# Graph network: edge messages summed per node, gated update, two relational layers

A Trainium2 kernel in raw Bass, and a series of changes to it. Each change is traced through the code, then its result is given.

The kernel first forms source rows `u` on the PE, drains them through ACT and stores them to HBM, while 20 windows of one-hot matmuls count edges. The pool then gathers `u` rows for each of 79 edge tiles into the slots of `gat`; the DVE adds the PE's attribute products in `add_rows`, ACT and DVE split the rectified rows into `rhi` and `rlo`, and the PE sums them per node with the one-hots in `oh`, four edge tiles to a unit. After the units the PE and ACT walk `jobs.list`: transposes, gate products, composed weights and two relational layers, each job in one of eight PSUM banks. Large parts of X, `x_sb` and `x1` serve several phases in turn, and counting semaphores such as `pre_ready`, `sums_done` and `bank_full` order the hand-overs.

## The inputs

The reference program's inputs, by name, type and shape:

~~~text
x: float32 [625, 512]
src: int32 [10000]
dst: int32 [10000]
edge_attr_128: float32 [10000, 128]
edge_type_2: int32 [10000]
L0_gnn_W1: float32 [512, 640]
L0_gnn_b1: float32 [512]
L0_gnn_W2: float32 [512, 512]
L0_gnn_b2: float32 [512]
L0_gnn_W_ih: float32 [1536, 512]
L0_gnn_W_hh: float32 [1536, 512]
L0_gnn_b_ih: float32 [1536]
L0_gnn_b_hh: float32 [1536]
L0_gnn_gamma: float32 [512]
L0_gnn_beta: float32 [512]
L0_gnn_run_mean: float32 [512]
L0_gnn_run_var: float32 [512]
L1_gnn_basis1: float32 [30, 512, 512]
L1_gnn_att1: float32 [2, 30]
L1_gnn_gate_w1: float32 [2, 512, 1]
L1_gnn_root1: float32 [512, 512]
L1_gnn_bias1: float32 [512]
L1_gnn_basis2: float32 [30, 512, 512]
L1_gnn_att2: float32 [2, 30]
L1_gnn_gate_w2: float32 [2, 512, 1]
L1_gnn_root2: float32 [512, 512]
L1_gnn_bias2: float32 [512]
~~~

## The kernel

This version passes the check below. Parts that the changes do not touch are left out, as marked.

~~~python
from contextlib import ExitStack
import numpy as np
import concourse.bass as bass
from concourse import mybir
from concourse.alu_op_type import AluOpType as ALU
ACT = mybir.ActivationFunctionType
AX = mybir.AxisListType
F32 = mybir.dt.float32
F32R = mybir.dt.float32r
F16 = mybir.dt.float16
BF16 = mybir.dt.bfloat16
I32 = mybir.dt.int32
P = 128
N = 625
NT = 5
NP = NT * P
E = 10000
ET = 80
H = 512
KT = H // P
ED = 128
BASES = 30
REL = 2
UNIT = 4
UNITS = ET // UNIT
FILLED = -(-E // P)
BEFORE = NT + UNITS + 1
EA_BANKS = (5, 7, 6, 6)
EARLY = 3
WIN = 32
WINS = NP // WIN
FOLD = P // WIN
SPAN = REL * NP // FOLD
REACH = 5
SLOT = P + SPAN + 2
RING = 2 * REACH
EARLY_AT = (4, 8, 13)
ATTRIBUTES_AT = (15, 16, 17)
SPLITS = 3
HOT_BY_DVE = 2
SPLIT_AT = (11, 13, 15)
SOURCE_AT = {1: (1, 2), 2: (3, 6), 3: (7, 10), 4: (11, 12)}
SOURCE_DONE = {2: (0, 1), 6: (2,), 10: (3,), 12: (4,)}
QTR = 4
GROUP = 16
BLK = 8
OVER = BASES - GROUP
ROWS = 8
CONSTS = 4
WT = H // (BLK * ROWS)
HALF = NP // 2
RN = REL * NP
EXACT = 4096
PACK = 8
GPACK = 128
BN_EPS = 1e-5
LN_EPS = 1e-5
W_AFTER_M = ((1, 3), (0, 2))
W_AFTER_OUT = (0, 2)
W_SPLIT_AT = {("z", 1): (0, 1), ("z", 3): (0, 0), ("out", 0, 3): (1, 1), ("out", 0, 4): (1, 0)}
PICKS = 4
PICK_GATE = {"r": 0, "z": 1, "in": 2, "hn": 3}
PICK_SOURCE, PICK_LAYER = 0, (1, 2)
SLOTS = 2
APART = 2
GATHERS = 2 * UNIT + 2
R_BY_ACT = (0, 2)
R_BY_DVE = (1, 3, 4)
PARTS = (("WihT", 0), ("WhhT", 0), ("WhhT", 2), ("WihT", 2), ("WihT", 1), ("WhhT", 1))
def plan_jobs():
    composed = [("w", layer, tile) for layer in range(2) for tile in range(WT)][EARLY:]
    jobs = []
    def compose():
        if composed:
            jobs.append((composed.pop(0), "A"))
# ... lines 76 to 94 left out
            compose()
        if n >= 2:
            jobs.append((("xT", 0, n - 2), "V"))
    for layer in range(2):
        for r in (1, 0):
            for n in range(NT):
                if (layer, r, n) == (0, 1, NT - 3):
                    jobs += [(("xT", 0, n + 1), "V"), (("xT", 0, n + 2), "V")]
                jobs.append((("M", layer, n, r), "V"))
                if layer == 0 and (r, n) in W_AFTER_M:
                    compose()
        for n in range(NT):
            jobs.append((("out", layer, n), "AV"[layer]))
            if layer == 0:
                if n >= 1:
                    jobs.append((("xT", 1, n - 1), "V"))
                if n in W_AFTER_OUT:
                    compose()
        if layer == 0:
            jobs.append((("xT", 1, NT - 1), "V"))
    return jobs
class Jobs:
    def __init__(self):
        self.list = plan_jobs()
# ... lines 119 to 126 left out
    def bank(self, name):
        return (self.at[name] + 7) % 8
def gnn_kernel(nc, t):
    jobs = Jobs()
    ctx = ExitStack()
    with ctx:
        def sb(name, shape, dt=F32):
            return ctx.enter_context(nc.sbuf_tensor(name, shape, dt))
        def sem(name):
            return ctx.enter_context(nc.semaphore(name))
        x_sb = sb("x_sb", [P, NT, H])
        with nc.sbuf_tensor("xT", [P, KT, NP], F32) as xT:
# ... lines 139 to 141 left out
        with nc.sbuf_tensor("RT_lo", [P, KT, NP], F32R) as RT_lo:
            pass
        x1 = sb("x1", [P, NT, H])
        with nc.sbuf_tensor("CT", [P, NT, RN], F32) as CT:
# ... lines 146 to 148 left out
        with nc.sbuf_tensor("R", [P, NT * H], F32) as R:
            pass
        xT_lo = sb("xT_lo", [P, KT, NP], F32R)
        with nc.sbuf_tensor("RT", [P, KT, NP], F32) as RT:
            pass
        xT_hi = sb("xT_hi", [P, KT, NP], F32R)
        with nc.sbuf_tensor("W2T", [P, KT, H], F32) as W2T:
            pass
        root_lo = sb("root_lo", [P, KT, H], F32R)
        with nc.sbuf_tensor("bn", [P, 2, H], F32) as bn:
            pass
        bn_r = sb("bn_r", [P, 2, H], F32R)
        with nc.sbuf_tensor("ev", [P, 2, H], F32) as ev:
            pass
        ev_r = sb("ev_r", [P, 2, H], F32R)
        with nc.sbuf_tensor("X", [P, 14 * 1024], F32) as X:
            pass
        with (nc.sbuf_tensor("x_kept", [P, 4608], F32),
              nc.sbuf_tensor("rhi", [P, 2, UNIT, H], F32R) as rhi,
              nc.sbuf_tensor("rlo", [P, 2, UNIT, H], F32R) as rlo,
              nc.sbuf_tensor("oh", [P, 2, UNIT, P], F32R) as oh):
            pass
        with (nc.sbuf_tensor("x_low", [P, 3072], F32),
              nc.sbuf_tensor("oh_next", [P, UNIT, P], F32R) as oh_next):
# ... lines 173 to 177 left out
        with nc.sbuf_tensor("bn_rows", [P, KT, H], F32) as bn_rows:
            pass
        with nc.sbuf_tensor("basis_apart", [P, QTR * 2 * H], F32) as basis_apart:
# ... lines 181 to 184 left out
        with nc.sbuf_tensor("iota", [P, RN], F16) as iota:
# ... lines 186 to 234 left out
        sel = sb("sel", [P, 2, 4, 32])
        gate = sb("gate", [P, 2, 2 * NT])
        stat = sb("stat", [P, 2, 6])
        mv = sb("mv", [P, 2, 2])
        sd = sb("sd", [P, 2, 2])
        epst = sb("epst", [P, 1])
        ones = sb("ones", [P, 1])
        ps = ctx.enter_context(nc.psum_tensor("ps", [P, 8, 512], F32))
        flat = ps[:].rearrange("p b n -> p (b n)")
        eaT = X[:, 0:1024].rearrange("p (s n) -> p s n", s=2)
        ea_hi, ea_lo = (xT_hi[:].rearrange("p k n -> p (k n)")[:, at:at + 2 * H].rearrange("p (s n) -> p s n", s=2)
                        for at in (H // 2, H // 2 + 2 * H))
        W1b_hi, W1b_lo = (xT_lo[:].rearrange("p k n -> p (k n)")[:, at:at + H] for at in (H, 2 * H))
        gat = [X[:, 1024 + s * H:1024 + (s + 1) * H] for s in range(UNIT)] + [x_sb[:, s] for s in range(UNIT)]
        gat += [X[:, 4096:4608], x_sb[:, UNIT]]
        pre = x1[:, 0:UNIT]
        W1bT = X[:, 4096:4608]
        W1aT = X[:, 4608:6656].rearrange("p (k n) -> p k n", k=KT)
        u_sb = X[:, 6656:9216].rearrange("p (k n) -> p k n", k=NT)
        hot = X[:, 9216:9216 + (RING + 1) * SLOT // 2].bitcast(BF16).rearrange("p (s n) -> p s n", s=RING + 1)
        pattern = X[:, 14160:14224].bitcast(F16)
        codef = X[:, 14224:14304]
        win_cnt = X[:, 14304:14304 + WINS]
        fold = X[:, 14160:14160 + WIN]
        far = X[:, 3584:3584 + (UNIT - HOT_BY_DVE) * P].rearrange("p (s n) -> p s n", n=P)
        early_ev = [ev[:, 0], ev[:, 1], R[:, 0:H]]
        drowf = X[0:ET, 14032:14160]
        def k_rows(at):
            return at.rearrange("p (k n) -> p k n", k=KT)
        part_at = (0, 4096, 8192, None, 0, 4096)
        part_raw = [bn_rows[:] if at is None else k_rows(X[:, at:at + KT * H]) for at in part_at]
# ... lines 266 to 343 left out
        u_drained = sem("u_drained")
        ea_done = sem("ea_done")
        pre_ready = sem("pre_ready")
        hi_ready = sem("hi_ready")
        lo_ready = sem("lo_ready")
        oh_ready = sem("oh_ready")
        far_ready = sem("far_ready")
        hot_by_act = sem("hot_by_act")
        next_ready = sem("next_ready")
        next_free = sem("next_free")
        sums_done = sem("sums_done")
        var_ready = sem("var_ready")
        std_ready = sem("std_ready")
        r_by_act = sem("r_by_act")
# ... lines 358 to 371 left out
        def filled(u):
            return min(UNIT, FILLED - u * UNIT)
        def drained_by(eng, name):
            e, n = jobs.drains[name]
            eng.wait_ge(drained[e], n)
        def full(eng, name):
            eng.wait_ge(bank_full, jobs.at[name] + 1)
        def basis_rows(layer, tile, group):
            blocks = t["basis"][layer].rearrange("b (c w n) o -> (b c) w (n o)", c=BLK, w=WT)
            return blocks[group * OVER * BLK:group * OVER * BLK + P, tile]
        def load_basis(eng, c):
# ... lines 383 to 394 left out
            eng.dma_start(basis[:, c % SLOTS].rearrange("p g s o -> p (g s o)"),
                         basis_rows(layer, tile, group)).then_inc(basis_in[c % SLOTS], 16)
        def windows(eng, tile):
            v = eng.value_load(wins[0:1, tile:tile + 1], min_val=0, max_val=PACK * PACK * (NT + 1) * UNITS)
            first = (v % PACK).with_bounds(min_val=0, max_val=NT - 1)
            end = (v // PACK % PACK).with_bounds(min_val=1, max_val=NT)
            return [first, end, v // (PACK * PACK)]
        def window_span(eng, w):
            v = eng.value_load(gspan[0:1, 0, w:w + 1], min_val=0, max_val=GPACK * GPACK)
            return (v % GPACK).with_bounds(min_val=0, max_val=ET - REACH), (v // GPACK).with_bounds(min_val=0, max_val=ET)
        def extras(eng, w):
            return eng.value_load(gspan[0:1, 1, w:w + 1], min_val=0, max_val=2 * GPACK + WINS * ET)
        block = ctx.enter_context(nc.Block())
        @block.sync
        def _(sp):
# ... lines 410 to 423 left out
            sp.wait_ge(bn_clear, 1)
            sp.dma_start(rows, t["rows"].broadcast_to([36, H])).then_inc(rows_in, 16)
            def load_gate_rows(layer):
                for r in range(REL):
                    src = t["gw"][layer][:, r].rearrange("a (k n) -> a k n", k=KT)
                    sp.dma_start(gate_rows[layer][r], src.broadcast_to([P, KT, P])).then_inc(gate_in[layer], 16)
            def store_sources(n):
                sp.wait_ge(u_drained, n + 1)
                sp.dma_start(t["u"][n * P:(n + 1) * P, :], u_sb[:, n]).then_inc(u_out, 16)
            def load_attributes(it):
                for s in range(2):
                    if it >= 1:
                        sp.wait_ge(ea_ready, 2 * (it - 1) + s + 1)
                    sp.dma_start(eaT[:, s], t["eaT"][:, it * (2 * UNIT * P) + s * H:it * (2 * UNIT * P) + (s + 1) * H]
                                 ).then_inc(ea_in[s], 16)
# ... lines 439 to 452 left out
            for half in range(SLOTS):
                rows_of_half = basis_rows(0, EARLY, half).rearrange("p (g n) -> p g n", g=4)
                slot = basis[:, half].rearrange("p g s o -> p g (s o)")
                for g in range(4):
# ... lines 457 to 459 left out
                    else:
                        sp.dma_start(bn_rows[:, g], t["bn"][g].broadcast_to([P, H])).then_inc(const_in, 16)
                    sp.dma_start(slot[:, g], rows_of_half[:, g]).then_inc(basis_in[half], 16)
            def load_part(i):
                which, q = PARTS[i]
                sp.dma_start(part_raw[i], t[which][:, :, q * H:(q + 1) * H]).then_inc(part_in[i], 16)
            nb = SLOTS * (EARLY + 1)
            for name, _ in jobs.list:
                if name[0] == "w":
# ... lines 469 to 473 left out
                    if (layer, tile) == (0, EARLY):
                        sp.wait_ge(sums_done, UNITS + 2)
                        for i in range(3):
                            load_part(i)
                        sp.dma_start(x_sb[:], t["x"]).then_inc(x_in, 16)
                    drained_by(sp, name)
                    sp.dma_start(t["w"][layer][tile][:, 0], ev[:, tile % 2]).then_inc(w_out[tile % 2], 16)
# ... lines 481 to 501 left out
            sp.wait_ge(u_out, 16 * NT)
        @block.gpsimd
        def _(pool):
            nc.gpsimd.memset(bn_r[:].bitcast(F32), 0.0).then_inc(bn_clear, 1)
            pool.wait_ge(idx_in, 64)
            pool.wait_ge(u_out, 16 * NT)
            pool.wait_ge(w1b_ready, 1)
            for e in range(FILLED):
                if e >= GATHERS:
                    pool.wait_ge(pre_ready, 4 + e - GATHERS + 1)
                nc.gpsimd.indirect_dma_start(
                    gat[e % GATHERS], None, t["u"][:, :],
                    bass.IndirectOffsetOnAxis(ap=esrc[:, e:e + 1], axis=0)).then_inc(gat_in[e % GATHERS], 16)
            def load_w(layer, r):
                src = t["w"][layer].rearrange("w (g r k c s) h o -> r k c h (w g) s o", g=4, r=REL, k=KT, c=2)
                for k in range(KT):
                    for c in range(2):
                        nc.gpsimd.dma_start(w_raw[64 * c:64 * c + 64, r, k], src[r, k, c, 0]).then_inc(w_in[r], 16)
            for layer in range(2):
                for q in range(2):
                    pool.wait_ge(w_out[q], 16 * (layer + 1) * WT // 2)
                full(pool, (("hn", NT - 1), ("M", 0, NT - 1, 0))[layer])
                for r in (1, 0):
                    load_w(layer, r)
        @block.scalar
        def _(act):
            def drain_u(n):
                act.wait_ge(u_acc, n + 1)
                nc.scalar.copy(u_sb[:, n], ps[:, 6 + n % 2]).then_inc(u_drained, 1)
# ... lines 531 to 538 left out
            nc.scalar.copy(second_two[:], picks_raw[:, 1, 0:1])
            nc.scalar.copy(bias[:], bias_raw).then_inc(bias_parts, 1)
            act.wait_ge(bias_parts, 1)
            nc.scalar.activation(bias_raw, bias_raw, ACT.Copy, scale=halves[:, 0:1]).then_inc(bias_parts, 1)
            def upper_attributes(u):
                act.wait_ge(ea_in[u % 2], 16 * (u // 2 + 1))
                act.wait_ge(ea_done, u * UNIT + UNIT)
                nc.scalar.copy(ea_hi[:, u % 2], eaT[:, u % 2]).then_inc(ea_hi_ready, 1)
# ... lines 547 to 578 left out
            w = WINS - 1
            act.wait_ge(ct_acc, WINS)
            for q in range(FOLD // 2):
                nc.scalar.copy(CT[WIN * (w % FOLD):WIN * (w % FOLD + 1), w // FOLD, q * SPAN:(q + 1) * SPAN],
                               ps[WIN * q:WIN * (q + 1), w % 3, 0:SPAN])
            nc.scalar.copy(win_cnt[0:P // 2, w:w + 1], ps[0:P // 2, w % 3, SPAN:SPAN + 1]).then_inc(last_drained, 1)
            def hot_rows(u):
                first = windows(act, u)[0]
                act.wait_ge(sums_done, u + 1)
                for s in range(HOT_BY_DVE, UNIT):
                    e = u * UNIT + s
                    ins = nc.scalar.activation(far[:, s - HOT_BY_DVE], iota[:, bass.ds(first * P, P)], ACT.Square,
                                               scale=-1.0, bias=dstf[:, e:e + 1])
                ins.then_inc(far_ready, 1)
                act.wait_ge(far_ready, u + 1)
                nc.scalar.activation(oh[:, u % 2, HOT_BY_DVE:UNIT], far, ACT.Relu, scale=-1.0,
                                     bias=ones[:, 0:1]).then_inc(hot_by_act, 1)
            act.wait_ge(wins_ready, 1)
            hot_rows(0)
            for u in range(UNITS):
                act.wait_ge(sums_done, u + 1)
                for s in range(filled(u)):
                    act.wait_ge(pre_ready, u * UNIT + s + 5)
                    into = rhi[:, u % 2, s] if s < SPLITS else pre[:, s]
                    nc.scalar.activation(into, pre[:, s], ACT.Relu).then_inc(hi_ready, 1)
                if u + 1 < UNITS:
                    hot_rows(u + 1)
                if u + 2 < UNITS:
                    upper_attributes(u + 2)
                if u == 3:
                    act.wait_ge(rows_in, 16)
                    nc.scalar.copy(b2, rows).then_inc(b2_parts, 1)
                if u == 4:
                    act.wait_ge(b2_parts, 1)
                    nc.scalar.activation(rows, rows, ACT.Copy, scale=halves[0:36, 0:1]).then_inc(b2_parts, 1)
                if u == 7:
                    act.wait_ge(b2_ready, 1)
                    act.wait_ge(w_out[0], 16 * 2)
                    nc.scalar.activation(b2_of_half[1], b2_of_half[0].bitcast(F32), ACT.Copy,
                                         scale=pick_sums[:, 1:2]).then_inc(b2_halves, 1)
                if u == 8:
                    act.wait_ge(b2_halves, 1)
                    nc.scalar.activation(b2_of_half[0], b2_of_half[0].bitcast(F32), ACT.Copy,
                                         scale=pick_sums[:, 0:1]).then_inc(b2_halves, 1)
                if UNITS - 8 <= u < UNITS - 8 + KT:
                    k = u - (UNITS - 8)
# ... lines 625 to 627 left out
            def drain_sums():
                act.wait_ge(sums_done, UNITS + 2)
                for n in R_BY_ACT:
                    nc.scalar.copy(R_v[:, n], ps[:, n]).then_inc(r_by_act, 1)
            def deviation(turn):
                act.wait_ge(x1_sum, turn + 1)
                nc.scalar.activation(sd[:, 0, 0:1], mv[:, 0, 1:2], ACT.Sqrt,
                                     bias=epst[:, 0:1]).then_inc(sd_ready, 1)
            def split_part(i):
                act.wait_ge(part_in[i], 16)
                nc.scalar.copy(part_hi[i], part_raw[i]).then_inc(part_hi_ready, 1)
            def open_gate(m):
                act.wait_ge(gate_sums, m + 1)
                nc.scalar.activation(gate[:, 0, 2 * m:2 * m + 2], gate[:, 0, 2 * m:2 * m + 2],
                                     ACT.Sigmoid).then_inc(gates_ready, 1)
            def split_w(layer, r):
                act.wait_ge(w_in[r], 16 * 2 * KT * (layer + 1))
                nc.scalar.copy(w_hi[:, r], w_raw[:, r]).then_inc(w_hi_ready, 1)
            nw = EARLY
            for name, e in jobs.list:
                kind = name[0]
                bank = ps[:, jobs.bank(name)]
                if e == "A":
# ... lines 651 to 661 left out
                    elif kind == "out":
                        ins = nc.scalar.activation(h1[:, name[2]], bank, ACT.Relu)
                    ins.then_inc(drained["A"], 1)
                if name == ("hn", 1):
                    act.wait_ge(flag_ready, 1)
# ... lines 667 to 672 left out
                if kind in ("RT", "agg", "xT", "M"):
# ... lines 674 to 683 left out
                    else:
# ... lines 685 to 688 left out
                        ins = nc.scalar.activation(Mhi[m][:, r], bank, ACT.Copy,
                                                   scale=gate[:, layer, 2 * m + r:2 * m + r + 1])
                    ins.then_inc(upper_ready, 1)
                if name == jobs.list[0][0]:
                    drain_sums()
# ... lines 694 to 697 left out
                if name == ("agg", KT - 1, 1):
                    for m in range(NT):
                        cols = slice(m * P, (m + 1) * P)
                        nc.scalar.copy(xT_hi[:, :, cols], xT[:, :, cols]).then_inc(x_hi_ready, 1)
                    act.wait_ge(var_ready, 1)
                    nc.scalar.activation(bn[:, 0], bn[:, 1], ACT.Sqrt).then_inc(std_ready, 1)
# ... lines 704 to 735 left out
        def _(dve):
            steps = [0]
            def step(ins):
                steps[0] += 1
                ins.then_inc(dve_step, 1)
                dve.wait_ge(dve_step, steps[0])
            dve.nop().then_inc(extra_ready, GPACK)
            dve.nop().then_inc(pre_ready, 4)
            dve.nop().then_inc(lo_ready, SPLITS)
            dve.nop().then_inc(hi_ready, UNIT)
            dve.nop().then_inc(next_ready, BEFORE)
            dve.memset(epst[:], LN_EPS)
            dve.memset(ones[:], 1.0)
            dve.memset(sel[:], 0.0)
            step(dve.memset(winf[:, 0:1], 0.0))
            dve.memset(hot[:, :, P + SPAN:], 1.0)
            dve.memset(zer, 0.0).then_inc(setup_ready, 1)
            dve.wait_ge(span_in, 48)
            step(dve.tensor_scalar(drow[:], drow[:], WIN.bit_length() - 1, None, ALU.arith_shift_right))
# ... lines 755 to 774 left out
            dve.tensor_reduce(ends[:, 0:1], has_first, AX.X, ALU.max)
            dve.tensor_reduce(ends[:, 1:2], has_end, AX.X, ALU.max).then_inc(ends_ready, 1)
            dve.tensor_copy(srcf[:], esrc[:])
            dve.tensor_copy(dstf[:], edst[:])
# ... lines 779 to 801 left out
            def lower_attributes(u):
                dve.wait_ge(ea_hi_ready, u + 1)
                dve.tensor_tensor(ea_lo[:, u % 2], eaT[:, u % 2], ea_hi[:, u % 2].bitcast(F32), ALU.subtract
                                  ).then_inc(ea_ready, 1)
            def hot_codes(slot, w, first, tiles):
                codes = codef[:, bass.ds(first, tiles)].rearrange("p (i n) -> p i n", n=1).broadcast_to([P, tiles, P])
                rows_of = pattern.rearrange("p (i n) -> p i n", i=1).broadcast_to([P, tiles, P])
                nc.vector.scalar_tensor_tensor(out=hot[:, slot:slot + tiles, 0:P], in0=rows_of, scalar=float(WIN * w),
                                               in1=codes, op0=ALU.add, op1=ALU.is_equal)
            def hot_keys(slot, tile):
                return dve.tensor_scalar(hot[:, slot, P:P + SPAN], iota[:, 0:SPAN], keyf[:, bass.ds(tile, 1)],
                                         None, ALU.is_equal)
            for w in range(WINS):
# ... lines 815 to 818 left out
                for i in range(REACH):
                    hot_keys((w * REACH + i) % RING, first + i).then_inc(hot_ready, 1)
                with dve.If(end > first + REACH):
                    earlier = extras(dve, w)
# ... lines 823 to 826 left out
                if w == SPLIT_AT[0] + 1:
                    dve.wait_ge(w1b_hi_ready, 1)
                    dve.tensor_tensor(W1b_lo, W1bT, W1b_hi.bitcast(F32), ALU.subtract).then_inc(w1b_ready, 1)
                if w - 1 in SPLIT_AT[1:]:
                    lower_attributes(SPLIT_AT[1:].index(w - 1))
# ... lines 832 to 837 left out
                if w == 3:
# ... lines 839 to 848 left out
                    step(dve.tensor_scalar(winp[:, 1], winp[:, 1], float(PACK), None, ALU.mult))
                    dve.tensor_tensor(wins[:], winp[:, 1], uspan[:, 0], ALU.add).then_inc(wins_ready, 1)
                if w == 2:
                    dve.tensor_reduce(pick_sums[:, 0:2], ident[:, 0:64].rearrange("p (q n) -> p q n", q=2)[:, :, 0:4],
# ... lines 853 to 857 left out
                    nc.vector.scalar_tensor_tensor(out=bias[:], in0=bias[:].bitcast(F32), scalar=halves[:, 1:2],
                                                   in1=bias_raw, op0=ALU.mult, op1=ALU.add).then_inc(bias_ready, 1)
            def add_rows(u, tiles):
                for s in tiles:
                    e = u * UNIT + s
                    dve.wait_ge(ea_done, e + 2 * UNIT + 1)
                    dve.wait_ge(gat_in[e % GATHERS], (e // GATHERS + 1) * 16)
                    if s < SPLITS:
                        dve.wait_ge(lo_ready, u * SPLITS + s + 1)
                    else:
                        dve.wait_ge(sums_done, u + 2)
                    dve.tensor_tensor(pre[:, s], ps[:, EA_BANKS[s]], gat[e % GATHERS], ALU.add
                                      ).then_inc(pre_ready, 1)
            def split(u, tiles):
                for s in tiles:
                    dve.wait_ge(hi_ready, UNIT + u * UNIT + s + 1)
                    nc.vector.scalar_tensor_tensor(
                        out=rlo[:, u % 2, s], in0=pre[:, s], scalar=0.0, in1=rhi[:, u % 2, s].bitcast(F32),
                        op0=ALU.max, op1=ALU.subtract).then_inc(lo_ready, 1)
            def one_hots(into, u, j, tiles=UNIT):
                nodes = iota[:, bass.ds(j * P, P)].rearrange("p (s n) -> p s n", s=1).broadcast_to([P, tiles, P])
                ends = dstf[:, u * UNIT:u * UNIT + tiles].rearrange(
                    "p (s n) -> p s n", n=1).broadcast_to([P, tiles, P])
                return dve.tensor_tensor(into, nodes, ends, ALU.is_equal)
            def unit(u, bounds):
                first, end, before = bounds
                dve.wait_ge(sums_done, u + 1)
                one_hots(oh[:, u % 2, 0:HOT_BY_DVE], u, first, HOT_BY_DVE).then_inc(oh_ready, 1)
                split(u, (0,))
                add_rows(u, range(UNIT - 1, filled(u)))
                split(u, range(1, SPLITS))
                ahead = windows(dve, (u + 1) % UNITS)
                if u == 6:
                    dve.tensor_reduce(fold, ident[:].rearrange("p (q d) -> p d q", q=FOLD), AX.X, ALU.add
                                      ).then_inc(fold_ready, 1)
                if u == 5:
                    dve.wait_ge(b2_parts, 2)
                    nc.vector.scalar_tensor_tensor(out=b2, in0=b2.bitcast(F32), scalar=halves[0:36, 1:2],
                                                   in1=rows, op0=ALU.mult, op1=ALU.add).then_inc(b2_ready, 1)
                with dve.If(end > first + 1):
                    with dve.Fori(first + 1, end) as j:
                        dve.wait_ge(next_free, j + before + (UNITS - u + 1))
                        one_hots(oh_next[:], u, j).then_inc(next_ready, 1)
                if u < UNITS - 1:
                    add_rows(u + 1, range(UNIT - 1))
                if u + 2 < UNITS:
                    lower_attributes(u + 2)
                return ahead
# ... lines 906 to 911 left out
            dve.tensor_copy(win_cnt[P // 2:P, w:w + 1], ps[P // 2:P, w % 3, SPAN:SPAN + 1]).then_inc(last_drained, 1)
            dve.wait_ge(wins_ready, 1)
            bounds = windows(dve, 0)
            for u in range(UNITS):
# ... lines 916 to 926 left out
            def layer_norm(rows_in, rows_out, turn, done):
                dve_bn = dve.bn_stats(stat[:, 0], rows_in)
                step(dve_bn)
                dve.bn_aggr(mv[:, 0], stat[:, 0]).then_inc(x1_sum, 1)
                dve.wait_ge(sd_ready, turn + 1)
                step(dve.reciprocal(sd[:, 0, 1:2], sd[:, 0, 0:1]))
                dve.tensor_scalar(rows_out, rows_in, mv[:, 0, 0:1], sd[:, 0, 1:2], ALU.subtract,
                                  ALU.mult).then_inc(done, 1)
            def counts_flag():
                dve.wait_ge(cnt_ready, 1)
                for q in range(2):
                    last = dve.tensor_reduce(flagf[:, q:q + 1], cnt[32 * q:32 * q + 1].bitcast(F32), AX.X, ALU.max)
                step(last)
                dve.tensor_scalar(flag[:], flagf[:, 0:1], flagf[:, 1:2], float(EXACT), ALU.max, ALU.is_ge
                                  ).then_inc(flag_ready, 1)
            def split_part(i):
                dve.wait_ge(part_hi_ready, i + 1)
                dve.tensor_tensor(part_lo[i], part_raw[i], part_hi[i].bitcast(F32), ALU.subtract
                                  ).then_inc(part_ready, 1)
            def split_w(layer, r):
                dve.wait_ge(w_hi_ready, 2 * layer + (2, 1)[r])
                dve.tensor_tensor(w_lo[:, r], w_raw[:, r], w_hi[:, r].bitcast(F32), ALU.subtract).then_inc(w_ready, 1)
            def mix(n):
                drained_by(dve, ("in", n))
# ... lines 951 to 958 left out
            def update(n):
                drained_by(dve, ("z", n))
                step(dve.tensor_tensor(x1[:, n], zed, x1[:, n], ALU.mult))
                step(dve.tensor_tensor(x1[:, n], x1[:, n], x_sb[:, n], ALU.add))
                layer_norm(x1[:, n], x1[:, n], n, x1_ready)
                dve.wait_ge(x1_ready, n + 1)
                gate_products(0, n)
            def gate_products(layer, m):
                dve.wait_ge(gate_in[layer], 16 * REL)
                for r in range(REL):
                    last = nc.vector.scalar_tensor_tensor(
                        out=dump[layer], in0=(x1, h1)[layer][:, m].rearrange("p (k n) -> p k n", k=KT),
                        scalar=1.0, in1=gate_rows[layer][r], op0=ALU.mult,
                        op1=ALU.mult, accum_out=gate[:, layer, 2 * m + r:2 * m + r + 1])
                    step(last)
                dve.nop().then_inc(gate_sums, 1)
# ... lines 975 to 1064 left out
        def _(pe):
# ... lines 1066 to 1070 left out
            def keep_clock(times):
                for _ in range(times):
                    pe.matmul(ps[:, 7], zer[:, 0:P], zer, start=True, stop=True)
# ... lines 1074 to 1085 left out
            def add_bias(bank, which, pick, start=True):
                return pe.matmul(bank, picks[:, pick:pick + 1].broadcast_to([P, P]), bias[:, which], start=start,
                                 stop=not start)
# ... lines 1089 to 1097 left out
            def source_bias(n):
                pe.wait_ge(bias_ready, 1)
                add_bias(ps[:, 6 + n % 2], 1, PICK_SOURCE, start=False).then_inc(u_acc, 1)
            def compose(bank, layer, tile, groups=(0, 1)):
                for group in groups:
                    c = 2 * (layer * WT + tile) + group
                    if c == APART:
                        pe.wait_ge(apart_in, 16)
                        held = basis_apart[:].rearrange("p (g s o) -> p g s o", g=QTR, s=2)
                    else:
                        missing = c > APART and c % SLOTS == APART % SLOTS
                        pe.wait_ge(basis_in[c % SLOTS], 16 * (c // SLOTS + 1 + 3 * (c >= SLOTS * EARLY) - missing))
                        held = basis[:, c % SLOTS]
                    for s2 in range(2):
                        s = 2 * group + s2
                        for g in range(4):
                            mm = pe.matmul(bank[32 * g:32 * g + 32], sel[:, layer, s],
                                           held[:, g, s2], start=(s == 0), stop=(s == 3),
                                           tile_position=(0, 32 * g))
                    if group == 0:
                        mm.then_inc(basis_used, 1)
                return mm
            def compose_early(i, group):
                if group == 0:
                    pe.wait_ge(sel_ready, 1)
                    if i >= 2:
                        pe.wait_ge(early_drained, i - 1)
                mm = compose(ps[:, 3 + i % 2], 0, i, (group,))
                if group == 1:
                    mm.then_inc(early_full, 1)
            keep_clock(4)
            source_rows(0, 0)
            source_rows(0, 1)
            pe.wait_ge(spans_in_sbuf, 1)
            ahead = window_span(pe, 0)
            def count_tile(bank, slot, start=False):
                return pe.matmul(bank, hot[:, slot, 0:P], hot[:, slot, P:P + SPAN + 1], start=start, stop=True,
                                 skip_group_check=True)
            def attributes(u, s):
                if s == 0:
                    pe.wait_ge(ea_ready, u + 1)
                pe.wait_ge(pre_ready, u * UNIT + s + (1, 1, 2, 4)[s])
                for i, (part, w) in enumerate(((ea_hi, W1b_hi), (ea_hi, W1b_lo), (ea_lo, W1b_hi))):
                    mm = pe.matmul(ps[:, EA_BANKS[s]], part[:, u % 2, s * P:(s + 1) * P], w,
                                   start=(i == 0), stop=(i == 2))
                mm.then_inc(ea_done, 1)
            for w in range(WINS):
                (first, end), ahead = ahead, window_span(pe, (w + 1) % WINS)
# ... lines 1146 to 1157 left out
                pe.matmul(bank[:, 0:32], zer[:, 0:P], zer[:, 0:32], start=False, stop=True,
                          skip_group_check=True).then_inc(ct_acc, 1)
                if w == 0:
                    pe.wait_ge(att_in, 32)
# ... lines 1162 to 1164 left out
                    for q in range(2):
                        mm = pe.matmul(ps[0:1, 4, q * ET:(q + 1) * ET], span7[:, q:q + 1], ident[0:ET, 0:ET],
                                       start=True, stop=True)
                    mm.then_inc(span_row, 1)
                for n, at in SOURCE_AT.items():
                    if w in at:
# ... lines 1171 to 1176 left out
                if w in ATTRIBUTES_AT:
                    if w == ATTRIBUTES_AT[0]:
                        pe.wait_ge(u_drained, NT)
                        pe.wait_ge(w1b_ready, 1)
                    attributes(0, ATTRIBUTES_AT.index(w))
            def window_sums(picked, u, j):
                into = ps[:, bass.ds(j, 1)].rearrange("p b n -> p (b n)")
                for s in range(filled(u)):
                    if s < SPLITS:
                        pe.matmul(into, picked[:, s], rhi[:, u % 2, s], start=False, stop=True, skip_group_check=True)
                        mm = pe.matmul(into, picked[:, s], rlo[:, u % 2, s], start=False, stop=True,
                                       skip_group_check=True)
                    else:
                        mm = pe.matmul(into, picked[:, s].bitcast(F32), pre[:, s], start=False,
                                       stop=True, skip_group_check=True)
                return mm
            def sums(u, span):
                first, end, before = span
                pe.wait_ge(lo_ready, (u + 1) * SPLITS + min(filled(u), SPLITS))
                pe.wait_ge(hi_ready, (u + 1) * UNIT + filled(u))
                pe.wait_ge(oh_ready, u + 1)
                pe.wait_ge(hot_by_act, u + 1)
                window_sums(oh[:, u % 2], u, first)
                with pe.If(end > first + 1):
                    with pe.Fori(first + 1, end) as j:
                        pe.wait_ge(next_ready, j + before + (UNITS - u + 1))
                        window_sums(oh_next, u, j).then_inc(next_free, 1)
                pe.matmul(ps[:, 0, 0:64], zer[:, 0:P], zer[:, 0:64], start=False, stop=True,
                          skip_group_check=True).then_inc(sums_done, 1)
            def clear_bank(n):
                pe.matmul(ps[:, n], zer[:, 0:P], zer, start=True, stop=True)
            def unit(u):
                attributes(u + 1, 0)
                attributes(u + 1, 1)
                span = windows(pe, u)
                attributes(u + 1, 2)
                if u == 0:
                    pe.wait_ge(last_drained, 2)
                    clear_bank((WINS - 1) % 3)
                sums(u, span)
                if filled(u + 1) == UNIT:
                    attributes(u + 1, UNIT - 1)
# ... lines 1219 to 1224 left out
            clear_bank((WINS - 2) % 3)
            pe.wait_ge(wins_ready, 1)
            attributes(0, UNIT - 1)
            for u in range(UNITS - 1):
                unit(u)
            bounds = windows(pe, UNITS - 1)
            pe.wait_ge(fold_ready, 1)
            pe.wait_ge(pre_ready, (UNITS - 1) * UNIT + 5)
            for w in range(WINS):
                q, d = w // (WINS // 2), w % (WINS // 2)
                mm = pe.matmul(ps[32 * q:32 * q + 4, 5, d * WIN:(d + 1) * WIN],
                               win_cnt[:, w:w + 1].broadcast_to([P, 4]), fold, start=True, stop=True,
                               tile_position=(0, 32 * q))
            mm.then_inc(cnt_full, 1)
            name = jobs.list[0][0]
            pe.wait_ge(pre_ready, FILLED + 4)
            compose(ps[:, jobs.bank(name)], name[1], name[2]).then_inc(bank_full, 1)
            sums(UNITS - 1, bounds)
            def products(bank, m, hi, lo, start=True, stop=False, lower_of=None):
                terms = [(a, w, k) for a, w in ((xT_hi, hi), (xT_hi, lo), (xT_lo, hi)) for k in range(KT)]
                for i, (a, w, k) in enumerate(terms):
                    if lower_of and i == 2 * KT:
                        drained_by(pe, lower_of)
                    mm = pe.matmul(bank, a[:, k, m * P:(m + 1) * P], w[:, k], start=(start and i == 0),
                                   stop=(stop and i == len(terms) - 1))
                return mm
            for turn, (name, _) in enumerate(jobs.list):
                kind = name[0]
                bank = ps[:, jobs.bank(name)]
# ... lines 1254 to 1266 left out
                    for k in range(KT):
                        mm = pe.transpose(bank[:, k * P:(k + 1) * P], R_v[:, name[1], k * P:(k + 1) * P],
                                          ident[:])
                elif kind == "agg":
                    _, o, h = name
                    if o == 0:
                        pe.wait_ge(upper_ready, jobs.upper[("RT", (NT // 2, NT - 1)[h])])
                    if (o, h) == (0, 0):
                        pe.wait_ge(cnt_ready, 1)
                        pe.wait_ge(b2_halves, 2)
                        pe.wait_ge(w2_ready, 1)
                    cols = slice(h * HALF, (h + 1) * HALF)
                    pe.matmul(bank[:, 0:HALF], b2_of_half[h][:, o * P:(o + 1) * P], cnt_rows, start=True, stop=False)
                    terms = [(a, w, k) for a, w in ((xT_hi, W2_hi), (RT_lo, W2_hi), (xT_hi, root_lo)) for k in range(KT)]
                    for i, (a, w, k) in enumerate(terms):
                        if o == 0 and i == KT:
                            drained_by(pe, ("RT", (NT // 2, NT - 1)[h]))
                        mm = pe.matmul(bank[:, 0:HALF], w[:, k, o * P:(o + 1) * P], a[:, k, cols],
                                       start=False, stop=(i == len(terms) - 1))
                elif kind in ("r", "z", "hn", "in"):
                    m = name[1]
                    if kind == "r" and m in (0, NT // 2):
                        drained_by(pe, ("agg", KT - 1, min(m, 1)))
# ... lines 1290 to 1311 left out
                        drained_by(pe, ("out", 0, m))
                        src = h1
                    for k in range(KT):
                        mm = pe.transpose(bank[:, k * P:(k + 1) * P], src[:, m, k * P:(k + 1) * P], ident[:])
                elif kind == "M":
                    _, layer, m, r = name
                    pe.wait_ge(upper_ready, jobs.upper[("xT", layer, m)])
                    if m == 0:
                        pe.wait_ge(w_ready, 2 * layer + (2, 1)[r])
                    mm = products(bank, m, w_hi[:, r], w_lo[:, r], stop=True, lower_of=("xT", layer, m))
                elif kind == "out":
                    _, layer, m = name
                    if m == 0:
                        pe.wait_ge(ct_rounded, NT)
                        pe.wait_ge(root_ready, layer + 1)
                    add_bias(bank, 1, PICK_LAYER[layer])
                    products(bank, m, root_hi, root_lo, start=False)
                    def sources(counts, dt):
                        for q in range(NT * REL):
# ... lines 1331 to 1333 left out
                            for half in (Mhi, Mlo):
                                last = q == NT * REL - 1 and half is Mlo
                                mm = pe.matmul(bank, counts[:, n, r * NP + m * P:r * NP + (m + 1) * P],
                                               half[n][:, r].bitcast(dt), start=False, stop=last)
                        mm.then_inc(bank_full, 1)
                    with pe.If(many < 1):
                        sources(CT_r, F32R)
                    with pe.If(many > 0):
                        sources(CT, F32)
                    continue
                mm.then_inc(bank_full, 1)
def kernel(**inputs):
    import concourse.bacc as bacc
# ... lines 1347 to 1349 left out
    def edge_columns(v, fill):
        return np.ascontiguousarray(np.concatenate([v, np.full(ET * P - E, fill, v.dtype)]).reshape(ET, P).T)
    def k_tiles(m):
        return np.ascontiguousarray(m.reshape(-1, P, m.shape[1]).transpose(1, 0, 2))
# ... lines 1354 to 1362 left out
    arrays = {
        "bias": bias,
        "halves": np.concatenate([odd, 1 - 2 * odd], axis=1).astype(f32),
        "picks": np.stack([np.ones((P, P), f32), np.tile((np.arange(P)[:, None] % 4 > 1).astype(f32), (1, P))], axis=1),
# ... lines 1367 to 1393 left out
        "iota": np.tile(np.arange(RN, dtype=np.float16), (P, 1)),
        "ident": np.eye(P, dtype=f32),
        "maskc": np.tile(np.eye(QTR, dtype=f32), (BASES, 1)),
# ... lines 1397 to 1399 left out
    t = {k[3:]: nc.dram_tensor(k, v.shape, mybir.dt.from_np(v.dtype), kind="ExternalInput").ap()
# ... lines 1401 to 1405 left out
    t["u"] = nc.dram_tensor("u_rows", (NP, H), F32, kind="Internal").ap()
    w = [nc.dram_tensor(f"w_layer{i}", (WT, P, 2, H), F32, kind="Internal").ap() for i in range(2)]
    t["w"] = w
    t["out"] = nc.dram_tensor("out_rows", (NP, H), F32, kind="ExternalOutput").ap()
# ... lines 1410 to 1413 left out
~~~

## The check

Each version is built for the chip and then run in the instruction-level simulator with its race detector on. The run must end, and the outputs must be finite and agree with the reference within bounds. A version can fail by a data race (a PSUM bank conflict among them), a semaphore race, a deadlock, NaN or inf, wrong values, a read of memory that it has not written, or a refusal by the build. The simulator fills memory that was never written with NaN and refuses most reads of bytes that still belong to an earlier tile.

## Change 1, to the kernel above

~~~diff
--- before.py
+++ after.py
@@ -63,7 +63,7 @@
 PICK_SOURCE, PICK_LAYER = 0, (1, 2)
 SLOTS = 2
 APART = 2
-GATHERS = 2 * UNIT + 2
+GATHERS = 2 * UNIT
 R_BY_ACT = (0, 2)
 R_BY_DVE = (1, 3, 4)
 PARTS = (("WihT", 0), ("WhhT", 0), ("WhhT", 2), ("WihT", 2), ("WihT", 1), ("WhhT", 1))
@@ -246,7 +246,6 @@
                         for at in (H // 2, H // 2 + 2 * H))
         W1b_hi, W1b_lo = (xT_lo[:].rearrange("p k n -> p (k n)")[:, at:at + H] for at in (H, 2 * H))
         gat = [X[:, 1024 + s * H:1024 + (s + 1) * H] for s in range(UNIT)] + [x_sb[:, s] for s in range(UNIT)]
-        gat += [X[:, 4096:4608], x_sb[:, UNIT]]
         pre = x1[:, 0:UNIT]
         W1bT = X[:, 4096:4608]
         W1aT = X[:, 4608:6656].rearrange("p (k n) -> p k n", k=KT)
@@ -505,7 +504,6 @@
             nc.gpsimd.memset(bn_r[:].bitcast(F32), 0.0).then_inc(bn_clear, 1)
             pool.wait_ge(idx_in, 64)
             pool.wait_ge(u_out, 16 * NT)
-            pool.wait_ge(w1b_ready, 1)
             for e in range(FILLED):
                 if e >= GATHERS:
                     pool.wait_ge(pre_ready, 4 + e - GATHERS + 1)
~~~

The change lowers GATHERS from ten to eight, drops the slots X[:, 4096:4608] and x_sb[:, UNIT] from gat, and removes the pool engine's wait on w1b_ready. Two things are to be checked: whether the remaining gat slots are free of earlier readers and writers once idx_in and u_out are reached, and whether the pre_ready wait before each slot's reuse matches eight slots.

`gat` now holds X columns 1024 to 3071 in four slots of 512, and `x_sb[:, 0]` to `x_sb[:, 3]`. In X, `eaT` ends at column 1024, `far` starts at 3584 and `W1bT` takes 4096 to 4607, so the DVE read that raises `w1b_ready` touches no slot. `u_out` reaches 80 only after five stores, each behind `u_drained`, which ACT raises after `u_acc` from the PE; the source matmuls are over and the rows to gather are in HBM. The load of `x_sb` from `t["x"]` and part 0's load into X columns 0 to 2047 come behind `sums_done` 22. No printed line touches the eight slots earlier, so they need no further wait.

`dve.nop().then_inc(pre_ready, 4)` starts the count, and `add_rows` takes the tiles in order, so the add of tile e brings it to e + 5. Gather e, from 8 on, waits for 4 + e - 8 + 1 = e - 3, which is the value after the add of tile e - 8. That add had itself waited for `gat_in[e % GATHERS]`, so the slot's earlier write and read are both complete. The last gather, 78, waits for 75 of 83.

Verdict: it passes the check.

Result: the version passed the check.

## Change 2, on top of change 1

This one passes the check and is taken as given; a later change starts from it.

~~~diff
--- before.py
+++ after.py
@@ -1268,7 +1268,7 @@
                 elif kind == "agg":
                     _, o, h = name
                     if o == 0:
-                        pe.wait_ge(upper_ready, jobs.upper[("RT", (NT // 2, NT - 1)[h])])
+                        drained_by(pe, ("RT", (NT // 2, NT - 1)[h]))
                     if (o, h) == (0, 0):
                         pe.wait_ge(cnt_ready, 1)
                         pe.wait_ge(b2_halves, 2)
@@ -1277,8 +1277,6 @@
                     pe.matmul(bank[:, 0:HALF], b2_of_half[h][:, o * P:(o + 1) * P], cnt_rows, start=True, stop=False)
                     terms = [(a, w, k) for a, w in ((xT_hi, W2_hi), (RT_lo, W2_hi), (xT_hi, root_lo)) for k in range(KT)]
                     for i, (a, w, k) in enumerate(terms):
-                        if o == 0 and i == KT:
-                            drained_by(pe, ("RT", (NT // 2, NT - 1)[h]))
                         mm = pe.matmul(bank[:, 0:HALF], w[:, k, o * P:(o + 1) * P], a[:, k, cols],
                                        start=False, stop=(i == len(terms) - 1))
                 elif kind in ("r", "z", "hn", "in"):
@@ -1313,10 +1311,10 @@
                         mm = pe.transpose(bank[:, k * P:(k + 1) * P], src[:, m, k * P:(k + 1) * P], ident[:])
                 elif kind == "M":
                     _, layer, m, r = name
-                    pe.wait_ge(upper_ready, jobs.upper[("xT", layer, m)])
+                    drained_by(pe, ("xT", layer, m))
                     if m == 0:
                         pe.wait_ge(w_ready, 2 * layer + (2, 1)[r])
-                    mm = products(bank, m, w_hi[:, r], w_lo[:, r], stop=True, lower_of=("xT", layer, m))
+                    mm = products(bank, m, w_hi[:, r], w_lo[:, r], stop=True)
                 elif kind == "out":
                     _, layer, m = name
                     if m == 0:
~~~

## Change 3, on top of change 1

~~~diff
--- before.py
+++ after.py
@@ -63,7 +63,7 @@
 PICK_SOURCE, PICK_LAYER = 0, (1, 2)
 SLOTS = 2
 APART = 2
-GATHERS = 2 * UNIT
+GATHERS = 2 * UNIT + 3
 R_BY_ACT = (0, 2)
 R_BY_DVE = (1, 3, 4)
 PARTS = (("WihT", 0), ("WhhT", 0), ("WhhT", 2), ("WihT", 2), ("WihT", 1), ("WhhT", 1))
@@ -245,7 +245,7 @@
         ea_hi, ea_lo = (xT_hi[:].rearrange("p k n -> p (k n)")[:, at:at + 2 * H].rearrange("p (s n) -> p s n", s=2)
                         for at in (H // 2, H // 2 + 2 * H))
         W1b_hi, W1b_lo = (xT_lo[:].rearrange("p k n -> p (k n)")[:, at:at + H] for at in (H, 2 * H))
-        gat = [X[:, 1024 + s * H:1024 + (s + 1) * H] for s in range(UNIT)] + [x_sb[:, s] for s in range(UNIT)]
+        gat = [X[:, 1024 + s * H:1024 + (s + 1) * H] for s in range(UNIT + 2)] + [x_sb[:, s] for s in range(NT)]
         pre = x1[:, 0:UNIT]
         W1bT = X[:, 4096:4608]
         W1aT = X[:, 4608:6656].rearrange("p (k n) -> p k n", k=KT)
~~~

The change raises GATHERS to eleven, with gat made of six consecutive slots of X from column 1024 and all five rows of x_sb. Two things are to be checked: whether the slot X[:, 3072:3584] shares no bytes with oh_next while either is live, and whether the slot X[:, 3584:4096] shares no bytes with far while either is live.

`oh_next` lies behind the 3072 columns of `x_low` in X's storage and is 4 x 128 = 512 columns wide: 3072 to 3583, exactly `gat[4]`. Gather 4 is below `GATHERS` = 11, so it has no `pre_ready` wait. Its add is in `add_rows(u + 1, range(UNIT - 1))` of unit 0, issued after the loop that fills `oh_next` under a `next_free` wait. A unit 0 reaching a second node tile can thus overwrite gathered rows.

`far` is X columns 3584 to 3839, and `gat[5]` is 3584 to 4095. Gather 5 also starts on `idx_in` and `u_out` alone and reports only on `gat_in[5]`, which the DVE awaits in `add_rows`. ACT's `hot_rows(0)` waits for `wins_ready` and `sums_done`, then writes `far` with `ACT.Square`. Neither count follows from that gather, so two writers of the same 256 columns are unordered.

This collision comes first. The DVE reaches its loop only past `split(u, (0,))`, which waits for `hi_ready` 5; the count starts at 4, and the fifth is ACT's Relu behind `hot_rows(0)`. The squares race with the gathered rows of tile 5.

Verdict: it fails with a data race.

Result: the version failed with a data race.

~~~text
RaceCondition: Single-core race (core 0)
WRITE(X) without proper synchronization with prior op WRITE(X) that updates gat_in5 to 16, but this WRITE only waited on gat_in5 >= 0. The prior op is SDMA packets on SWDGE queue 0 (qPoolDynamic) engines 0,1,2,3,4,5,6,7,8,9,10,11,12,13,14,15 (#5 on engine 0).
Prior Instruction I-265 :  PL DMACopy out=[dt.float32@X_set+3584:[[14336, 128], [1, 512]]] in=[dt.float32@u_rows_set:[[512, 640], [1, 512]], dt.int32@esrc_set+5:[[80, 128], [1, 1]], R[Pool_last_index_263]] queue=qPoolDynamic mode=Copy oob_is_err=True cce_op=AluOpType.bypass single_packet=False ant_dge_precooked=False  update:S[gat_in5]+=16
[cut]
~~~

## Change 4, on top of change 2

~~~diff
--- before.py
+++ after.py
@@ -63,7 +63,7 @@
 PICK_SOURCE, PICK_LAYER = 0, (1, 2)
 SLOTS = 2
 APART = 2
-GATHERS = 2 * UNIT
+GATHERS = 2 * UNIT + 2
 R_BY_ACT = (0, 2)
 R_BY_DVE = (1, 3, 4)
 PARTS = (("WihT", 0), ("WhhT", 0), ("WhhT", 2), ("WihT", 2), ("WihT", 1), ("WhhT", 1))
@@ -246,6 +246,7 @@
                         for at in (H // 2, H // 2 + 2 * H))
         W1b_hi, W1b_lo = (xT_lo[:].rearrange("p k n -> p (k n)")[:, at:at + H] for at in (H, 2 * H))
         gat = [X[:, 1024 + s * H:1024 + (s + 1) * H] for s in range(UNIT)] + [x_sb[:, s] for s in range(UNIT)]
+        gat += [X[:, 4096:4608], x_sb[:, UNIT]]
         pre = x1[:, 0:UNIT]
         W1bT = X[:, 4096:4608]
         W1aT = X[:, 4608:6656].rearrange("p (k n) -> p k n", k=KT)
@@ -504,6 +505,7 @@
             nc.gpsimd.memset(bn_r[:].bitcast(F32), 0.0).then_inc(bn_clear, 1)
             pool.wait_ge(idx_in, 64)
             pool.wait_ge(u_out, 16 * NT)
+            pool.wait_ge(w1b_ready, 1)
             for e in range(FILLED):
                 if e >= GATHERS:
                     pool.wait_ge(pre_ready, 4 + e - GATHERS + 1)
~~~

The change raises GATHERS from eight to ten, adds X[:, 4096:4608] and x_sb[:, UNIT] to gat, and makes the pool engine wait on w1b_ready before gathering. Two things are to be checked: whether w1b_ready is raised only after every read of W1bT and without needing a gather, and whether x_sb[:, UNIT] is free from the first gather until its last add_rows.

`gat[8]` is `X[:, 4096:4608]`, the columns of `W1bT`. The DVE subtraction into `W1b_lo` waits for `w1b_hi_ready`, reads `W1bT`, and raises `w1b_ready` on completion; `attributes` reads the split copies inside `xT_lo`, not `W1bT`. The pool's wait therefore puts gather 8 behind that read. The subtraction belongs to window 12, while the DVE's waits on `gat_in` are in `add_rows`, defined below the window loop. Those adds also need `ea_done` from `attributes`, which the PE starts at window 15 behind its own `w1b_ready` wait. The consumers of the gathers are downstream, so no circle closes.

`x_sb[:, UNIT]` is `gat[9]`, filled by gathers 9, 19, up to 69. From 10 on, gather e waits for `pre_ready` 4 + e - 10 + 1 = e - 5, the value after the add of tile e - 10, so ten slots match ten tiles. The load of all `x_sb` waits for `sums_done` 22. The last `sums` needs `lo_ready` 63, whose last split follows `hi_ready` and so the add of tile 78. Part 1's load into X columns 4096 to 6143 stands behind the same wait, past the last use of both slots.

Verdict: it passes the check.

Result: the version passed the check.

## Change 5, on top of change 1

~~~diff
--- before.py
+++ after.py
@@ -98,8 +98,8 @@
     for layer in range(2):
         for r in (1, 0):
             for n in range(NT):
-                if (layer, r, n) == (0, 1, NT - 3):
-                    jobs += [(("xT", 0, n + 1), "V"), (("xT", 0, n + 2), "V")]
+                if (layer, r, n) == (0, 1, NT - 2):
+                    jobs += [(("xT", 0, n), "V"), (("xT", 0, n + 1), "V")]
                 jobs.append((("M", layer, n, r), "V"))
                 if layer == 0 and (r, n) in W_AFTER_M:
                     compose()
@@ -246,6 +246,7 @@
                         for at in (H // 2, H // 2 + 2 * H))
         W1b_hi, W1b_lo = (xT_lo[:].rearrange("p k n -> p (k n)")[:, at:at + H] for at in (H, 2 * H))
         gat = [X[:, 1024 + s * H:1024 + (s + 1) * H] for s in range(UNIT)] + [x_sb[:, s] for s in range(UNIT)]
+        gat += [X[:, 4096:4608], x_sb[:, UNIT]]
         pre = x1[:, 0:UNIT]
         W1bT = X[:, 4096:4608]
         W1aT = X[:, 4608:6656].rearrange("p (k n) -> p k n", k=KT)
@@ -504,6 +505,7 @@
             nc.gpsimd.memset(bn_r[:].bitcast(F32), 0.0).then_inc(bn_clear, 1)
             pool.wait_ge(idx_in, 64)
             pool.wait_ge(u_out, 16 * NT)
+            pool.wait_ge(w1b_ready, 1)
             for e in range(FILLED):
                 if e >= GATHERS:
                     pool.wait_ge(pre_ready, 4 + e - GATHERS + 1)
~~~

The change moves two layer-0 xT jobs one M later, appends two entries to gat with GATHERS unchanged, and makes the pool engine wait on w1b_ready. Two things are to be checked: whether the new jobs.list keeps each xT ahead of its M with banks and drain counts consistent on all engines, and whether w1b_ready can be raised before any gather has run.

The pair `xT` 3 and 4 now follows `M` (0, 2, 1) and precedes `M` (0, 3, 1). M 2 needs `xT` 2, appended earlier by the `n >= 2` line; M 3 and M 4 find their transposes two jobs or more ahead, so `jobs.upper[("xT", layer, m)]` and `lower_of` name work already issued. `self.list = plan_jobs()` builds one list that the PE and ACT both walk; `bank(name)` is `(self.at[name] + 7) % 8`, `full` waits for `jobs.at[name] + 1`, and the PE raises `bank_full` once per job. Positions, banks and counts move together by name.

`w1b_ready` is raised by the DVE's subtraction into `W1b_lo` in window 12. The waits on `gat_in` are in `add_rows`, defined below the window loop, and its adds need `ea_done` from `attributes`, which the PE begins at window 15 after its own wait on `w1b_ready`. The gathers' consumers are thus downstream of the signal, and the pool's wait ends without a gather.

`GATHERS` stays 8, so `gat[e % GATHERS]` picks entries 0 to 7; the two appended entries are never addressed, and `pre_ready` e - 3 still matches the add of tile e - 8.

Verdict: it passes the check.

Result: the version passed the check.
